# A change to a kernel

A Trainium2 kernel in Tile for eight cores. Each change is traced through the code before it is run; then its result is given, and at the end why.

## The inputs

From the reference program:

~~~python
kernel_name = 'mk_xattn_ffn_d2_seqx_r4_b75a77'
~~~

The reference program's inputs, by name, type and shape, before any split over the cores:

~~~text
x: bfloat16 [16, 256, 256]
ctx_1024: bfloat16 [16, 256, 256]
L0_ffn_gate_w: bfloat16 [256, 8]
L0_ffn_gate_b: bfloat16 [8]
L0_ffn_w1: bfloat16 [8, 256, 1024]
L0_ffn_b1: bfloat16 [8, 1024]
L0_ffn_w2: bfloat16 [8, 1024, 256]
L0_ffn_b2: bfloat16 [8, 256]
L1_xattn_w_q: bfloat16 [256, 256]
L1_xattn_w_kv: bfloat16 [512, 256]
L1_xattn_w_out: bfloat16 [256, 256]
L1_xattn_b_out: bfloat16 [256]
L1_ffn_w1: bfloat16 [1024, 256]
L1_ffn_b1: bfloat16 [1024]
L1_ffn_w2: bfloat16 [256, 1024]
L1_ffn_b2: bfloat16 [256]
~~~

## The kernel

This version passes the check below.

~~~python
import ml_dtypes
import numpy as np
from concourse import mybir
F32 = mybir.dt.float32
BF16 = mybir.dt.bfloat16
U32 = mybir.dt.uint32
F16 = mybir.dt.float16
ACTF = mybir.ActivationFunctionType
OP = mybir.AluOpType
AX = mybir.AxisListType
H, DK, D, E, FF, HID = 16, 16, 256, 8, 1024, 1024
EPS = 1e-5
def input_shard_spec():
    every = ("core_a", "core_b", "hbm")
    return {"x": (every, None, None), "ctx_1024": (every, None, None)}
def kernel(tc, ins, outs):
    nc = tc.nc
    V, S, G, T = nc.vector, nc.scalar, nc.gpsimd, nc.tensor
    out = outs[0]
    from contextlib import ExitStack
    with ExitStack() as stack, ExitStack() as stack2:
        cpool = stack.enter_context(tc.tile_pool(name="consts", bufs=1))
        wk = stack.enter_context(tc.tile_pool(name="work", bufs=2))
        ps = stack.enter_context(tc.psum_pool(name="psum", bufs=1))
        def const(shape, dt, name):
            return cpool.tile(shape, dt, name=name)
        xf = ins["x"][:, :, :].flatten_outer_dims()
        cf = ins["ctx_1024"][:, :, :].flatten_outer_dims()
        xsb = const([128, 4, D], BF16, "xsb")
        csb = const([128, 4, D], BF16, "csb")
        ctxT = const([128, 2, 512], BF16, "ctxT")
        wqT = const([128, 2, D], BF16, "wqT")
        wkvT = const([128, 2, 2 * D], BF16, "wkvT")
        woT = const([128, 2, D], BF16, "woT")
        w1fT = const([128, 2, HID], BF16, "w1fT")
        w2fT = const([128, 8, D], BF16, "w2fT")
        b1T = const([128, 1, 64], BF16, "b1T")
        par = (np.arange(128) // 16) % 2
        cst = np.concatenate([np.stack([1.0 - par, par], 1), np.tile(np.arange(8.0), (128, 1)),
                              np.full((128, 4), -0.5)], 1).astype(np.float32)
        cst_t = nc.inline_tensor(cst, name="c_misc")
        ident_t = nc.inline_tensor(np.eye(128).astype(ml_dtypes.bfloat16), name="c_ident")
        heads = np.arange(128) // 16
        same_t = nc.inline_tensor(np.concatenate([heads[:, None] == np.arange(8)[None], heads[:, None] == heads[None]],
                                                 1).astype(ml_dtypes.bfloat16), name="c_heads")
        same = const([128, 136], BF16, "same")
        cm = const([128, 14], F32, "cm")
        pmask, iota8, mhalf = cm[:, 0:2], cm[:, 2:10], cm[:, 10:14]
        identb = const([128, 128], BF16, "identb")
        gw = const([128, 2, E], BF16, "gw")
        gb = const([128, E], BF16, "gb")
        b2e = const([E, D], BF16, "b2e")
        bo = const([128, D], BF16, "bo")
        b2f = const([128, D], BF16, "b2f")
        b1f = const([128, HID], BF16, "b1f")
        w1_sb = [const([128, 2, FF], BF16, f"w1_{e}") for e in range(E)]
        w2_sb = [const([128, 8, D], BF16, f"w2_{e}") for e in range(E)]
        v0 = const([128, 4, H, 17], BF16, "v0")
        v1 = const([128, 4, H, 17], BF16, "v1")
        zero = const([128, 512], BF16, "zero")
        junk = const([128, 1], F32, "junk")
        ones = const([128, 512], BF16, "ones")
        def load_expert(e):
            nc.sync.dma_start(out=w1_sb[e][:], in_=ins["L0_ffn_w1"][e, :, :].rearrange("(c p) f -> p c f", p=128))
            nc.sync.dma_start(out=w2_sb[e][:], in_=ins["L0_ffn_w2"][e, :, :].rearrange("(c p) d -> p c d", p=128))
        def load_rows(q, dst, src, hb):
            q.dma_start(out=dst[:, 2 * hb:2 * hb + 2, :],
                        in_=src[hb * 256:(hb + 1) * 256, :].rearrange("(b p) d -> p b d", p=128))
        G.memset(bo[:], 0.0)
        G.memset(b1f[:], 0.0)
        load_rows(nc.sync, xsb, xf, 0)
        nc.sync.dma_start_transpose(out=ctxT[:], in_=cf)
        nc.scalar.dma_start(out=cm[:], in_=cst_t[:])
        nc.scalar.dma_start(out=identb[:], in_=ident_t[:])
        load_rows(nc.scalar, csb, cf, 0)
        load_rows(nc.scalar, xsb, xf, 1)
        load_rows(nc.scalar, csb, cf, 1)
        nc.sync.dma_start_transpose(out=wkvT[:], in_=ins["L1_xattn_w_kv"][:, :])
        nc.sync.dma_start_transpose(out=wqT[:], in_=ins["L1_xattn_w_q"][:, :])
        nc.scalar.dma_start(out=gw[:], in_=ins["L0_ffn_gate_w"][:, :].rearrange("(c p) e -> p c e", p=128))
        nc.scalar.dma_start(out=gb[:], in_=ins["L0_ffn_gate_b"][:].partition_broadcast(128))
        nc.sync.dma_start_transpose(out=b1T[:], in_=ins["L0_ffn_b1"][:, :].rearrange("e (c p) -> (e c) p", p=128))
        load_expert(0)
        load_expert(1)
        nc.sync.dma_start(out=same[:], in_=same_t[:])
        nc.sync.dma_start(out=b2e[:], in_=ins["L0_ffn_b2"][:, :])
        nc.sync.dma_start(out=bo[0:1, :], in_=ins["L1_xattn_b_out"][:].unsqueeze(0))
        nc.sync.dma_start(out=b2f[:], in_=ins["L1_ffn_b2"][:].partition_broadcast(128))
        nc.sync.dma_start(out=b1f[0:1, :], in_=ins["L1_ffn_b1"][:].unsqueeze(0))
        for e in range(2, E):
            load_expert(e)
        nc.sync.dma_start_transpose(out=woT[:], in_=ins["L1_xattn_w_out"][:, :])
        nc.sync.dma_start_transpose(out=w1fT[:], in_=ins["L1_ffn_w1"][:, :])
        nc.sync.dma_start_transpose(out=w2fT[:], in_=ins["L1_ffn_w2"][:, :])
        x1 = const([128, 4, D], F32, "x1")
        acc = const([128, 4, D], F32, "acc")
        x3 = x1
        send = [const([128, n, D], BF16, f"send{i}") for i, n in enumerate((2, 1, 1))]
        k1T = const([128, 2, 512], BF16, "k1T")
        w2q = const([128, 8, D], BF16, "w2q")
        bqh = const([128, D], F16, "bqh")
        b1c = const([128, 64], F32, "b1c")
        def mm(shape, dt=F32):
            return ps.tile(shape, dt, name="mm", tag="mm", bufs=2)
        def layernorm(src, nb, dst):
            st = wk.tile([128, nb, 6], F32, name="st", tag="st")
            mv = wk.tile([128, nb, 2], F32, name="mv", tag="mv")
            for i in range(nb):
                V.bn_stats(out=st[:, i, :], in_=src[:, i, :])
                V.bn_aggr(out=mv[:, i, :], in_=st[:, i, :])
            rs = wk.tile([128, nb], F32, name="rs", tag="rs")
            G.tensor_scalar(out=rs[:], in0=mv[:, :, 1], scalar1=EPS, scalar2=None, op0=OP.add)
            G.tensor_tensor(out=rs[:], in0=rs[:], in1=mhalf[:, :nb], op=OP.pow)
            for i in range(nb):
                V.tensor_scalar(out=dst[:, i, :], in0=src[:, i, :], scalar1=mv[:, i, 0:1], scalar2=rs[:, i:i + 1],
                                op0=OP.subtract, op1=OP.mult)
        def transposes(src, nb):
            t = mm([128, 1024], BF16)
            for c in range(2):
                for i in range(nb):
                    o = (c * nb + i) * 128
                    T.transpose(t[:, o:o + 128], src[:, i, c * 128:(c + 1) * 128], identb[:])
            return t[:, :2 * nb * 128].rearrange("p (c n) -> p c n", c=2)
        def masked(psrc, qm):
            for c in range(2):
                for k in range(2):
                    V.tensor_scalar(out=qm[c][:, k, :], in0=psrc[:, c, :], scalar1=pmask[:, k:k + 1],
                                    scalar2=None, op0=OP.mult)
        def warm(func):
            S.activation(out=junk[:], in_=pmask[:, 0:1], func=func)
        def qtiles(nq):
            return [wk.tile([128, 2, nq], BF16, name=f"qm{c}", tag=f"qm{c}") for c in range(2)]
        def quant43(src, dst, n, relu, X):
            u = wk.tile([128, n], F32, name="fq_u", tag="fqu")
            s = wk.tile([128, n], F32, name="fq_s", tag="fqs")
            q = wk.tile([128, n], BF16, name="fq_q", tag="fqq")
            mag = src
            if not relu:
                V.scalar_tensor_tensor(out=u[:], in0=src, scalar=-1.0, in1=src, op0=OP.mult, op1=OP.max)
                mag = u[:]
            V.tensor_scalar(out=u[:], in0=mag, scalar1=2.0 ** -6, scalar2=2.0 ** 20, op0=OP.max, op1=OP.mult)
            if relu:
                V.scalar_tensor_tensor(out=s[:], in0=src, scalar=0.0, in1=u[:], op0=OP.max, op1=OP.add)
            else:
                V.tensor_tensor(out=s[:], in0=src, in1=u[:], op=OP.add)
            X.tensor_tensor(out=q[:], in0=s[:], in1=u[:], op=OP.subtract)
            X.tensor_scalar(out=dst, in0=q[:], scalar1=2.0 ** 120, scalar2=2.0 ** -120, op0=OP.mult, op1=OP.mult)
        def attention(qm, kT, vaug, b0, nb, avs):
            nq = nb * 128
            kc, vb = (b0 // 2) * 256, (b0 // 2) * 2
            units = [(c, rp, kb) for c in range(2) for rp in range(2) for kb in range(2)]
            exs = {}
            def qk(u):
                c, rp, kb = units[u]
                sc = ps.tile([128, 2, 512], F32, name="sc", tag="sc", bufs=2)
                for j in range(2):
                    r = (2 * rp + j) * 32
                    T.matmul(sc[:, j, :2 * nq], lhsT=kT[r:r + 32, c, kc + kb * 128:kc + kb * 128 + 128],
                             rhs=qm[c][r:r + 32, :, :], start=True, stop=True)
                ex = wk.tile([128, 2, 512], BF16, name="ex", tag="ex", bufs=3)
                S.activation(out=ex[:, :, :2 * nq], in_=sc[:, :, :2 * nq], func=ACTF.Exp, scale=0.25)
                exs[u] = ex
            def av(u):
                c, rp, kb = units[u]
                ex = exs.pop(u)
                if u == 0:
                    for i in range(nb):
                        avs.append(ps.tile([128, H * 17], F32, name=f"av{i}", tag="av", bufs=2))
                for j in range(2):
                    for par in range(2):
                        h = c * 8 + (2 * rp + j) * 2 + par
                        for i in range(nb):
                            T.matmul(avs[i][:, h * 17:(h + 1) * 17],
                                     lhsT=ex[:, j, par * nq + i * 128:par * nq + (i + 1) * 128],
                                     rhs=vaug[:, vb + kb, h, :], start=(u == 0 and j == 0 and par == 0),
                                     stop=(u == 7 and j == 1 and par == 1), skip_group_check=True)
            return [(lambda u=u: qk(u), lambda u=u: av(u)) for u in range(8)]
        def safe_attention(qm, kT, vaug, b0, nb, avs):
            kc, vb = (b0 // 2) * 256, (b0 // 2) * 2
            def head(h):
                c, r = h // 8, (h % 8) // 2 * 32
                if h == 0:
                    for i in range(nb):
                        avs.append(ps.tile([128, H * 17], F32, name=f"sav{i}", tag="av", bufs=2))
                for i in range(nb):
                    sc = mm([128, 256])
                    T.matmul(sc[:], lhsT=qm[c][r:r + 32, h % 2, i * 128:(i + 1) * 128], rhs=kT[r:r + 32, c, kc:kc + 256],
                             start=True, stop=True)
                    nm = wk.tile([128, 1], F32, name="nm", tag="nm")
                    V.reduce_max(out=nm[:], in_=sc[:], axis=AX.X)
                    V.tensor_scalar(out=nm[:], in0=nm[:], scalar1=-0.25, scalar2=None, op0=OP.mult)
                    pr = wk.tile([128, 256], BF16, name="pr", tag="pr")
                    S.activation(out=pr[:], in_=sc[:], func=ACTF.Exp, scale=0.25, bias=nm[:])
                    t = ps.tile([128, 2, 128], BF16, name="spt", tag="sc", bufs=2)
                    for kb in range(2):
                        T.transpose(t[:, kb, :], pr[:, kb * 128:(kb + 1) * 128], identb[:])
                    pT = wk.tile([128, 2, 128], BF16, name="pT", tag="pT")
                    V.tensor_copy(out=pT[:], in_=t[:])
                    for kb in range(2):
                        T.matmul(avs[i][:, h * 17:(h + 1) * 17], lhsT=pT[:, kb, :], rhs=vaug[:, vb + kb, h, :],
                                 start=(h == 0 and kb == 0), stop=(h == H - 1 and kb == 1), skip_group_check=True)
            return [lambda h=h: head(h) for h in range(H)]
        def normalize(avs, dsts):
            rcs = []
            for av in avs:
                a = av[:].rearrange("p (h d) -> p h d", d=17)
                rcs.append(wk.tile([128, H, 1], F32, name="rc", tag="rc"))
                V.reciprocal(out=rcs[-1][:], in_=a[:, :, 16:17])
            for av, rc, dst in zip(avs, rcs, dsts):
                a = av[:].rearrange("p (h d) -> p h d", d=17)
                V.tensor_tensor(out=dst, in0=a[:, :, 0:16], in1=rc[:].to_broadcast([128, H, 16]), op=OP.mult)
        def attn0(g, attention=attention):
            b0, nb = 2 * g, 2
            xn = wk.tile([128, nb, D], BF16, name="xn", tag="xn")
            layernorm(xsb[:, b0:b0 + nb, :], nb, xn)
            qm = qtiles(nb * 128)
            avs = []
            def begin():
                masked(transposes(xn, nb), qm)
            def end():
                nrm = [wk.tile([128, H, 16], F32, name="nrm", tag="nrm") for _ in range(nb)]
                normalize(avs, [n[:] for n in nrm])
                for i in range(nb):
                    V.tensor_tensor(out=x1[:, b0 + i, :], in0=nrm[i][:].rearrange("p h d -> p (h d)"),
                                    in1=xsb[:, b0 + i, :], op=OP.add)
            return [begin], attention(qm, ctxT, v0, b0, nb, avs), [end]
        def prep_kv():
            def kstep(oc):
                p = ps.tile([128, 2, 512], F32, name="kp", tag="sc", bufs=2)[:, 0, :]
                for c in range(2):
                    T.matmul(p, lhsT=wkvT[:, c, oc * 128:(oc + 1) * 128], rhs=ctxT[:, c, :],
                             start=(c == 0), stop=(c == 1))
                S.activation(out=k1T[:, oc, :], in_=p, func=ACTF.Copy)
            def vstep(b):
                p = mm([128, D])
                for c in range(2):
                    T.matmul(p[:], lhsT=ctxT[:, c, b * 128:(b + 1) * 128], rhs=wkvT[:, c, D:],
                             start=(c == 0), stop=(c == 1))
                V.tensor_copy(out=v1[:, b, :, 0:16], in_=p[:].rearrange("p (h d) -> p h d", h=H))
            return [lambda: kstep(0), lambda: kstep(1)] + [lambda b=b: vstep(b) for b in range(4)]
        def prep_ffn():
            def small():
                V.tensor_copy(out=bqh[:], in_=b2f[:])
            def wstep(k):
                quant43(w2fT[:, 2 * k:2 * k + 2, :].rearrange("p j n -> p (j n)"),
                        w2q[:, 2 * k:2 * k + 2, :].rearrange("p j n -> p (j n)"), 512, False, (V, G)[k % 2])
            return [small] + [lambda k=k: wstep(k) for k in range(4)]
        def route(b0, nb):
            st = {}
            nq = nb * 128
            w = wk.tile([128, nb, E], F32, name="wr", tag="wr")
            xT = wk.tile([128, 2, nq], BF16, name="xT", tag="xT")
            def ln():
                xnf = wk.tile([128, nb, D], F32, name="xnf", tag="xnf", bufs=1)
                layernorm(x1[:, b0:b0 + nb, :], nb, xnf)
                st["hi"] = hi = wk.tile([128, nb, D], BF16, name="hi", tag="xn")
                st["lo"] = lo = wk.tile([128, nb, D], BF16, name="lo", tag="lo", bufs=1)
                V.tensor_copy(out=hi[:], in_=xnf[:])
                V.tensor_tensor(out=lo[:], in0=xnf[:], in1=hi[:], op=OP.subtract)
            def thi():
                V.tensor_copy(out=xT[:], in_=transposes(st["hi"], nb))
            def tlo():
                st["xTl"] = xTl = wk.tile([128, 2, nq], BF16, name="xTl", tag="xTl", bufs=1)
                V.tensor_copy(out=xTl[:], in_=transposes(st["lo"], nb))
            def logits():
                lgp = mm([128, nb, E])
                for i in range(nb):
                    k = 0
                    for src in (xT, st["xTl"]):
                        for c in range(2):
                            T.matmul(lgp[:, i, :], lhsT=src[:, c, i * 128:(i + 1) * 128], rhs=gw[:, c, :],
                                     start=(k == 0), stop=(k == 3))
                            k += 1
                lg = wk.tile([128, nb, E], F32, name="lg", tag="lg")
                V.tensor_tensor(out=lg[:], in0=lgp[:], in1=gb[:].unsqueeze(1).to_broadcast([128, nb, E]), op=OP.add)
                m1 = wk.tile([128, nb, 8], F32, name="m1", tag="m1")
                i1 = wk.tile([128, nb, 8], U32, name="i1", tag="i1")
                fi = wk.tile([128, nb, 2], F32, name="fi", tag="fi")
                oh = wk.tile([128, nb, E], F32, name="oh", tag="oh")
                for i in range(nb):
                    V.max(out=m1[:, i, :], in_=lg[:, i, :])
                    V.max_index(out=i1[:, i, :], in_max=m1[:, i, :], in_values=lg[:, i, :])
                V.tensor_copy(out=fi[:], in_=i1[:, :, 0:2])
                dd = wk.tile([128, nb], F32, name="dd", tag="dd")
                V.tensor_tensor(out=dd[:], in0=m1[:, :, 1], in1=m1[:, :, 0], op=OP.subtract)
                st["dd"], st["fi"], st["oh"] = dd, fi, oh
            def weights():
                dd, fi, oh = st["dd"], st["fi"], st["oh"]
                th = wk.tile([128, nb], F32, name="th", tag="th")
                S.activation(out=th[:], in_=dd[:], func=ACTF.Tanh, scale=0.5)
                w1c = wk.tile([128, nb], F32, name="w1c", tag="w1c")
                w2c = wk.tile([128, nb], F32, name="w2c", tag="w2c")
                V.tensor_scalar(out=w1c[:], in0=th[:], scalar1=-0.5, scalar2=0.5, op0=OP.mult, op1=OP.add)
                V.tensor_scalar(out=w2c[:], in0=th[:], scalar1=0.5, scalar2=0.5, op0=OP.mult, op1=OP.add)
                for i in range(nb):
                    V.tensor_scalar(out=oh[:, i, :], in0=iota8, scalar1=fi[:, i, 0:1], scalar2=w1c[:, i:i + 1],
                                    op0=OP.is_equal, op1=OP.mult)
                    V.tensor_scalar(out=w[:, i, :], in0=iota8, scalar1=fi[:, i, 1:2], scalar2=w2c[:, i:i + 1],
                                    op0=OP.is_equal, op1=OP.mult)
                V.tensor_tensor(out=w[:], in0=w[:], in1=oh[:], op=OP.add)
                st["wb"] = wb = wk.tile([128, nb, E], BF16, name="wb", tag="wb")
                V.tensor_copy(out=wb[:], in_=w[:])
            def bias():
                t = mm([128, 1024], BF16)
                for i in range(nb):
                    T.transpose(t[:E, i * 128:(i + 1) * 128], st["wb"][:, i, :], identb[:])
                st["wT"] = wT = wk.tile([E, nq], BF16, name="wT", tag="wT")
                V.tensor_copy(out=wT[:], in_=t[:E, :nq])
            def bias2():
                p = mm([128, nb, D])
                for i in range(nb):
                    T.matmul(p[:, i, :], lhsT=st["wT"][:, i * 128:(i + 1) * 128], rhs=b2e[:], start=True, stop=True)
                V.tensor_tensor(out=acc[:, b0:b0 + nb, :], in0=p[:], in1=acc[:, b0:b0 + nb, :], op=OP.add)
            return xT, w, [ln, thi, tlo, logits, weights], [bias, bias2]
        def moe(b0, nb, xT, w):
            nq = nb * 128
            hs = {}
            def stage1(e, t):
                if t == 0:
                    hs[e] = wk.tile([128, 8, nq], BF16, name="hT", tag="hT")
                p = ps.tile([128, 4, nq], F32, name="hp", tag="sc", bufs=2)
                for j in range(4):
                    fc = t * 4 + j
                    for c in range(2):
                        T.matmul(p[:, j, :], lhsT=w1_sb[e][:, c, fc * 128:(fc + 1) * 128], rhs=xT[:, c, :],
                                 start=(c == 0), stop=(c == 1))
                for j in range(4):
                    fc = t * 4 + j
                    S.activation(out=hs[e][:, fc, :], in_=p[:, j, :], func=ACTF.Gelu,
                                 bias=b1c[:, e * 8 + fc:e * 8 + fc + 1])
            def stage2(e, i):
                p = mm([128, D])
                for fc in range(8):
                    T.matmul(p[:], lhsT=hs[e][:, fc, i * 128:(i + 1) * 128], rhs=w2_sb[e][:, fc, :],
                             start=(fc == 0), stop=(fc == 7))
                V.scalar_tensor_tensor(out=acc[:, b0 + i, :], in0=p[:], scalar=w[:, i, e:e + 1],
                                       in1=(acc if e else x1)[:, b0 + i, :], op0=OP.mult, op1=OP.add)
            steps = []
            for e in range(E):
                for t in range(2):
                    steps.append(lambda e=e, t=t: stage1(e, t))
                    if e and (e < E - 1 or nb == 1):
                        if t < nb:
                            steps.append(lambda e=e, t=t: stage2(e - 1, t))
                    elif e and t:
                        steps.append(lambda e=e: stage2(e - 1, 0))
            steps.append(lambda: stage2(E - 1, 0))
            for e in (E - 2, E - 1):
                for i in range(1, nb):
                    steps.append(lambda e=e, i=i: stage2(e, i))
            return steps
        def attn1(b0, nb, attention=attention):
            nq = nb * 128
            qm = qtiles(nq)
            st = {}
            avs = []
            def ln():
                st["xn"] = xn = wk.tile([128, nb, D], BF16, name="xn2", tag="xn")
                layernorm(acc[:, b0:b0 + nb, :], nb, xn)
            def tr():
                st["xT"] = xT = wk.tile([128, 2, nq], BF16, name="x2T", tag="x2T", bufs=1)
                V.tensor_copy(out=xT[:], in_=transposes(st["xn"], nb))
            def q():
                p = mm([128, 2, nq])
                for oc in range(2):
                    for c in range(2):
                        T.matmul(p[:, oc, :], lhsT=wqT[:, c, oc * 128:(oc + 1) * 128], rhs=st["xT"][:, c, :],
                                 start=(c == 0), stop=(c == 1))
                masked(p[:], qm)
            def nrm():
                st["o"] = o = wk.tile([128, nb, D], BF16, name="o", tag="o")
                normalize(avs, [o[:, i, :].rearrange("p (h d) -> p h d", h=H) for i in range(nb)])
            def otr():
                st["oT"] = oT = wk.tile([128, 2, nq], BF16, name="oT", tag="oT", bufs=1)
                V.tensor_copy(out=oT[:], in_=transposes(st["o"], nb))
            def oproj():
                pp = mm([128, nb, D])
                for i in range(nb):
                    for c in range(2):
                        T.matmul(pp[:, i, :], lhsT=st["oT"][:, c, i * 128:(i + 1) * 128], rhs=woT[:, c, :],
                                 start=(c == 0), stop=False)
                    T.matmul(pp[:, i, :], lhsT=ones[:, :128], rhs=bo[:], start=False, stop=True)
                V.tensor_tensor(out=x3[:, b0:b0 + nb, :], in0=pp[:], in1=acc[:, b0:b0 + nb, :], op=OP.add)
            return [ln, tr, q], attention(qm, k1T, v1, b0, nb, avs), [nrm, otr, oproj]
        def ffn1(b0, nb, qeng, early=False):
            nq = nb * 128
            st = {}
            def ln():
                st["xn"] = xn = wk.tile([128, nb, D], BF16, name="xn3", tag="xn")
                layernorm(x3[:, b0:b0 + nb, :], nb, xn)
            def tr():
                st["xT"] = xT = wk.tile([128, 2, nq], BF16, name="x3T", tag="x3T", bufs=1)
                V.tensor_copy(out=xT[:], in_=transposes(st["xn"], nb))
            def up(t):
                if t == 0:
                    st["hq"] = wk.tile([128, 8, nq], BF16, name="hq", tag="hq")
                n = 512 // nq
                p = mm([128, n, nq])
                for j in range(n):
                    fc = t * n + j
                    for c in range(2):
                        T.matmul(p[:, j, :], lhsT=w1fT[:, c, fc * 128:(fc + 1) * 128], rhs=st["xT"][:, c, :],
                                 start=(c == 0), stop=False)
                    T.matmul(p[:, j, :], lhsT=b1f[:, fc * 128:(fc + 1) * 128], rhs=ones[:, :nq], start=False, stop=True)
                quant43(p[:].rearrange("p j n -> p (j n)"),
                        st["hq"][:, t * n:(t + 1) * n, :].rearrange("p j n -> p (j n)"), 512, True, qeng(t))
            def bias8():
                st["p8"] = [ps.tile([128, 4, nq], F32, name="p8", tag="sc", bufs=2) for _ in range(2)]
                for fc in range(8):
                    T.matmul(st["p8"][fc // 4][:, fc % 4, :], lhsT=b1f[:, fc * 128:(fc + 1) * 128], rhs=ones[:, :nq], start=(fc % 4 == 0),
                             stop=False, skip_group_check=True)
            def up8(t):
                if t == 0:
                    st["hq"] = wk.tile([128, 8, nq], BF16, name="hq", tag="hq")
                p = st["p8"][t]
                for fc in range(4 * t, 4 * t + 4):
                    for c in range(2):
                        T.matmul(p[:, fc % 4, :], lhsT=w1fT[:, c, fc * 128:(fc + 1) * 128], rhs=st["xT"][:, c, :],
                                 start=False, stop=(fc % 4 == 3 and c == 1), skip_group_check=True)
                quant43(p[:].rearrange("p j n -> p (j n)"),
                        st["hq"][:, 4 * t:4 * t + 4, :].rearrange("p j n -> p (j n)"), 512, True, qeng(t))
            def down(i):
                p = mm([128, D])
                for fc in range(8):
                    T.matmul(p[:], lhsT=st["hq"][:, fc, i * 128:(i + 1) * 128], rhs=w2q[:, fc, :],
                             start=(fc == 0), stop=(fc == 7))
                y = wk.tile([128, D], F16, name="y", tag="y")
                V.tensor_tensor(out=y[:], in0=p[:], in1=bqh[:], op=OP.add)
                V.tensor_tensor(out=send[max(b0 - 1, 0)][:, i, :], in0=y[:], in1=x3[:, b0 + i, :], op=OP.add)
            return [ln, tr], ([bias8] + [lambda t=t: up8(t) for t in range(2)] if early else
                              [lambda t=t: up(t) for t in range(nq // 64)]), [lambda i=i: down(i) for i in range(nb)]
        def run(steps):
            for f in steps:
                f()
        def place(main, at):
            for k, f in enumerate(main):
                for h in at.pop(k, []):
                    h()
                f()
            for k in sorted(at):
                run(at[k])
        def pipe(units, ahead=2):
            steps = [u[0] for u in units[:ahead]]
            for k, u in enumerate(units):
                if k + ahead < len(units):
                    steps.append(units[k + ahead][0])
                steps.append(u[1])
            return steps
        gstat = const([128, 3], BF16, "gstat")
        gvf = const([128, 16], BF16, "gvf")
        gall = const([128, 8, 16], BF16, "gall")
        gint = const([128, 1], mybir.dt.int32, "gint")
        def guard():
            st = {}
            def squares(j):
                st[j] = sq = wk.tile([128, 2, 512], BF16, name="sq", tag="ex", bufs=3)
                G.tensor_tensor(out=sq[:], in0=(ctxT, k1T)[j][:], in1=(ctxT, k1T)[j][:], op=OP.mult)
            def norms(j, c):
                if j == 0 and c == 0:
                    st["n"] = wk.tile([8, 4], F32, name="gn", tag="gn", bufs=1)
                p = mm([8, 512])
                T.matmul(p[:], lhsT=same[:, 0:8], rhs=st[j][:, c, :], start=True, stop=True)
                V.reduce_max(out=st["n"][:, 2 * j + c:2 * j + c + 1], in_=p[:], axis=AX.X)
            def gram():
                p = mm([128, 2, 128])
                for oc in range(2):
                    for c in range(2):
                        T.matmul(p[:, oc, :], lhsT=wqT[:, c, oc * 128:(oc + 1) * 128],
                                 rhs=wqT[:, c, oc * 128:(oc + 1) * 128], start=(c == 0), stop=(c == 1))
                st["g"] = gm = wk.tile([128, 2, 128], BF16, name="gm", tag="gm", bufs=1)
                for oc in range(2):
                    V.tensor_tensor(out=gm[:, oc, :], in0=p[:, oc, :], in1=same[:, 8:136], op=OP.mult)
            def gram2():
                p = mm([128, 2, 128])
                for oc in range(2):
                    T.matmul(p[:, oc, :], lhsT=st["g"][:, oc, :], rhs=st["g"][:, oc, :], start=True, stop=True)
                ab = wk.tile([128, 2, 128], F32, name="gab", tag="gab", bufs=1)
                V.tensor_copy(out=ab[:], in_=p[:])
                V.scalar_tensor_tensor(out=ab[:], in0=ab[:], scalar=-1.0, in1=ab[:], op0=OP.mult, op1=OP.max)
                r = wk.tile([128, 2], F32, name="gr", tag="gr", bufs=1)
                V.reduce_sum(out=r[:], in_=ab[:], axis=AX.X)
                V.tensor_tensor(out=gstat[:, 0:1], in0=r[:, 0:1], in1=r[:, 1:2], op=OP.max)
            def rows():
                n = st["n"][:].rearrange("p (j c) -> p j c", c=2)
                V.tensor_tensor(out=gstat[0:8, 1:3], in0=n[:, :, 0], in1=n[:, :, 1], op=OP.max)
                p = mm([1, 3, 128])
                for j in range(3):
                    T.matmul(p[:, j, :], lhsT=gstat[:, j:j + 1], rhs=identb[:], start=True, stop=True)
                m = wk.tile([1, 3], F32, name="gm3", tag="gm3", bufs=1)
                V.reduce_max(out=m[:], in_=p[:], axis=AX.X)
                V.tensor_tensor(out=m[:, 0:1], in0=m[:, 0:1], in1=m[:, 2:3], op=OP.mult)
                V.tensor_tensor(out=m[:, 0:1], in0=m[:, 0:1], in1=m[:, 2:3], op=OP.mult)
                V.tensor_scalar(out=m[:, 0:1], in0=m[:, 0:1], scalar1=9e4, scalar2=None, op0=OP.is_le)
                V.tensor_scalar(out=m[:, 1:2], in0=m[:, 1:2], scalar1=300.0, scalar2=m[:, 0:1], op0=OP.is_le,
                                op1=OP.mult)
                st["v"] = v = wk.tile([1, 16], BF16, name="gv", tag="gv", bufs=1)
                V.tensor_scalar(out=v[:], in0=m[:, 1:2].to_broadcast([1, 16]), scalar1=-1.0, scalar2=1.0, op0=OP.mult,
                                op1=OP.add)
            def spread():
                p = mm([128, 16])
                T.matmul(p[:], lhsT=ones[0:1, 0:128], rhs=st["v"][:], start=True, stop=True)
                V.tensor_copy(out=gvf[:], in_=p[:])
                with tc.collective(replica_groups=[list(range(8))], shared_outs=[gall[:]], sems=1) as g:
                    inc = g.remote_dma_broadcast_einops(gall[:], gvf[:], remote_sem=g.sems[0], repeat="R p f -> S p R f")
                    g.wait_inc(g.sems[0], inc, acquire=[gall[:]])
            def flag():
                m = wk.tile([128, 1], F32, name="gf", tag="gf", bufs=1)
                V.reduce_max(out=m[:], in_=gall[:].rearrange("p r f -> p (r f)"), axis=AX.X)
                V.tensor_copy(out=gint[:], in_=m[:])
            return ([lambda: squares(0), lambda: squares(1), gram] + [lambda c=c: norms(0, c) for c in range(2)] + [gram2]
                    + [lambda c=c: norms(1, c) for c in range(2)] + [rows, spread, flag])
        def redo():
            for g in range(2):
                a, m, e = attn0(g, safe_attention)
                run(a + m + e)
                xT, w, ra, rb = route(2 * g, 2)
                run(ra + moe(2 * g, 2, xT, w) + rb)
                a, m, e = attn1(2 * g, 2, safe_attention)
                run(a + m + e)
                for b0, nb in ([(0, 2)], [(2, 1), (3, 1)])[g]:
                    a, u, d = ffn1(b0, nb, lambda t: V)
                    run(a + u + d)
            with tc.collective(replica_groups=[list(range(8))], shared_outs=[e[:] for e in every], sems=3) as cc:
                for k in range(3):
                    gather(cc, k)
        pieces = [(0, 2), (2, 1), (3, 1)]
        every = [const([128, 8, nb, D], BF16, f"every{b0}") for b0, nb in pieces]
        of = out[:, :, :].flatten_outer_dims().rearrange("(r b p) d -> p r b d", p=128, b=4)
        def gather(cc, k):
            b0, nb = pieces[k]
            inc = cc.remote_dma_broadcast_einops(every[k][:].rearrange("p r b d -> p r (b d)"),
                                                 send[k][:].rearrange("p b d -> p (b d)"), remote_sem=cc.sems[k],
                                                 repeat="R p f -> S p R f")
            cc.wait_inc(cc.sems[k], inc, acquire=[every[k][:]])
            for i in range(nb):
                for h in range(2):
                    q = nc.scalar if k == 2 and h else nc.sync
                    q.dma_start(out=of[:, 4 * h:4 * h + 4, b0 + i], in_=every[k][:, 4 * h:4 * h + 4, i])
        def start():
            V.memset(zero[:], 0.0)
            V.memset(ones[:], 1.0)
            G.memset(gstat[:], 0.0)
            G.memset(v0[:, :, :, 16:17], 1.0)
            p = mm([128, 512])
            for _ in range(9):
                T.matmul(p[:], lhsT=zero[:, 0:128], rhs=zero[:], start=True, stop=True)
        def vcopy(g):
            c4 = csb[:, 2 * g:2 * g + 2, :].rearrange("p b (h d) -> p b h d", h=H)
            if g == 0:
                S.activation(out=v0[:, 0:2, :, 0:16], in_=c4, func=ACTF.Copy)
            else:
                G.tensor_copy(out=v0[:, 2:4, :, 0:16], in_=c4)
        with tc.manual_schedule(engines={mybir.EngineType.PE, mybir.EngineType.Activation,
                                         mybir.EngineType.Pool}):
            with tc.manual_schedule(engines={mybir.EngineType.DVE}):
                start()
                kv = prep_kv()
                run(kv[:2])
                a0b, a0m, a0e = attn0(0)
                vcopy(0)
                run(a0b)
                a1b, a1m, a1e = attn0(1)
                vcopy(1)
                G.memset(v1[:, :, :, 16:17], 1.0)
                xT0, w0, r0a, r0b = route(0, 2)
                place(pipe(a0m + a1m), {
                    2: kv[2:4], 8: a1b, 18: a0e, 20: r0a[:1], 30: r0a[1:2]})
            warm(ACTF.Gelu)
            V.tensor_copy(out=b1c[:], in_=b1T[:, 0, :])
            run(a1e)
            xT1, w1_, r1a, r1b = route(2, 2)
            pf = prep_ffn()
            gd = guard()
            gd[0]()
            gd[1]()
            m0 = moe(0, 2, xT0, w0)
            m1 = moe(2, 2, xT1, w1_)
            place(m0, {1: r0a[2:3], 2: r0a[3:4], 3: r0a[4:], 5: r1a[:1], 7: r0b[:1], 8: r0b[1:], 9: r1a[1:2], 10: r1a[2:3], 11: r1a[3:4], 12: r1a[4:],
                       17: r1b[:1], 19: kv[4:5], 21: kv[5:],
                       13: pf[:1], 14: pf[1:2], 16: pf[2:3], 18: pf[3:4], 20: pf[4:5], 22: gd[2:3], 23: gd[3:4], 24: gd[4:5],
                       25: gd[5:6], 26: gd[6:7], 27: gd[7:8], 28: gd[8:9], 29: gd[9:10]})
            q0b, q0m, q0e = attn1(0, 2)
            f0a, f0u, f0d = ffn1(0, 2, lambda t: (V, G)[t % 2])
            q0b[0]()
            cc = stack2.enter_context(tc.collective(replica_groups=[list(range(8))], shared_outs=[e[:] for e in every],
                                                    sems=3))
            t = [attn1(b, 1) for b in (2, 3)]
            m1[0]()
            aq = pipe(q0m)
            place(m1[1:], {5: q0b[1:2], 7: q0b[2:3], 8: [r1b[1], lambda: warm(ACTF.Exp)] + aq[:2], 9: aq[2:] + q0e[:1], 11: q0e[1:2],
                           13: q0e[2:3] + f0a[:1], 16: f0a[1:2], 17: f0u[:1], 18: f0u[1:2], 20: f0u[2:3], 21: f0u[3:4],
                           len(m1) - 3: [lambda: warm(ACTF.Exp), t[0][0][0]]})
            f = [ffn1(2, 1, lambda t: V), ffn1(3, 1, lambda t: (G, V)[t], True)]
            run(f0d[:1])
            t[0][0][1]()
            run(f0d[1:])
            t[0][0][2]()
            t[1][0][0]()
            gather(cc, 0)
            place(pipe(t[0][1] + t[1][1]), {
                6: t[1][0][1:2], 8: t[1][0][2:3], 18: t[0][2][:1], 21: t[0][2][1:2], 23: t[0][2][2:3] + f[0][0][:1],
                29: f[0][0][1:2], 31: f[0][1][:1]})
            dp = ps.tile([128, 128], F32, name="dp", tag="av", bufs=2)
            def dummy(n):
                for _ in range(n):
                    T.matmul(dp[:], lhsT=zero[:, 0:128], rhs=zero[:, 0:128], start=True, stop=True)
            with tc.high_priority():
                t[1][2][0]()
            f[1][1][0]()
            with tc.high_priority():
                t[1][2][1]()
            dummy(4)
            with tc.high_priority():
                t[1][2][2]()
                f[1][0][0]()
            run(f[0][1][1:])
            dummy(12)
            with tc.high_priority():
                f[1][0][1]()
                dummy(4)
                run(f[1][1][1:])
            run(f[0][2])
            gather(cc, 1)
            dummy(12)
            with tc.high_priority():
                run(f[1][2])
            gather(cc, 2)
            stack2.close()
            gd[10]()
        with tc.If(nc.values_load(gint[0:1, 0:1], min_val=0, max_val=1)):
            redo()
~~~

## The check

Each version is built for the chip and then run in the instruction-level simulator with its race detector on. The run must end, and the outputs must be finite and agree with the reference within bounds. A version can fail by a data race, a semaphore race, a deadlock, NaN or inf, wrong values, a read of memory that it has not written, or a refusal by the build. The simulator fills memory that was never written with NaN and refuses most reads of bytes that still belong to an earlier tile. Tile gives a tile its slot at its first write; tiles of one tag take their slots in the order in which the code first writes them, while other ready work may be reordered; a deadlock over slots is found when the kernel is built.

## Change 1, to the kernel above

~~~diff
--- before.py
+++ after.py
@@ -59,6 +59,7 @@
         v1 = const([128, 4, H, 17], BF16, "v1")
         zero = const([128, 512], BF16, "zero")
         junk = const([128, 1], F32, "junk")
+        low = const([128, 1], F32, "low")
         ones = const([128, 512], BF16, "ones")
         def load_expert(e):
             nc.sync.dma_start(out=w1_sb[e][:], in_=ins["L0_ffn_w1"][e, :, :].rearrange("(c p) f -> p c f", p=128))
@@ -129,22 +130,30 @@
         def warm(func):
             S.activation(out=junk[:], in_=pmask[:, 0:1], func=func)
         def qtiles(nq):
-            return [wk.tile([128, 2, nq], BF16, name=f"qm{c}", tag=f"qm{c}") for c in range(2)]
+            return [wk.tile([128, 2, nq], BF16, name=f"qm{c}", tag=f"qm{c}", bufs=3) for c in range(2)]
         def quant43(src, dst, n, relu, X):
-            u = wk.tile([128, n], F32, name="fq_u", tag="fqu")
-            s = wk.tile([128, n], F32, name="fq_s", tag="fqs")
+            u = wk.tile([128, n], F32, name="fq_u", tag="fqu", bufs=3)
+            s = wk.tile([128, n], F32, name="fq_s", tag="fqs", bufs=3)
             q = wk.tile([128, n], BF16, name="fq_q", tag="fqq")
+            if X is S:
+                S.activation(out=u[:], in_=src, func=ACTF.Relu, scale=2.0 ** 20, bias=low[:])
+                V.scalar_tensor_tensor(out=s[:], in0=u[:], scalar=2.0 ** 14, in1=src, op0=OP.add, op1=OP.add)
+                V.scalar_tensor_tensor(out=q[:], in0=s[:], scalar=2.0 ** 14, in1=u[:], op0=OP.subtract,
+                                       op1=OP.subtract)
+                V.tensor_scalar(out=dst, in0=q[:], scalar1=0.0, scalar2=2.0 ** 120, op0=OP.max, op1=OP.mult)
+                return
             mag = src
             if not relu:
                 V.scalar_tensor_tensor(out=u[:], in0=src, scalar=-1.0, in1=src, op0=OP.mult, op1=OP.max)
                 mag = u[:]
             V.tensor_scalar(out=u[:], in0=mag, scalar1=2.0 ** -6, scalar2=2.0 ** 20, op0=OP.max, op1=OP.mult)
+            V.tensor_tensor(out=s[:], in0=src, in1=u[:], op=OP.add)
+            X.tensor_tensor(out=q[:], in0=s[:], in1=u[:], op=OP.subtract)
             if relu:
-                V.scalar_tensor_tensor(out=s[:], in0=src, scalar=0.0, in1=u[:], op0=OP.max, op1=OP.add)
+                X.tensor_scalar(out=dst, in0=q[:], scalar1=0.0, scalar2=2.0 ** 120, op0=OP.max, op1=OP.mult)
             else:
-                V.tensor_tensor(out=s[:], in0=src, in1=u[:], op=OP.add)
-            X.tensor_tensor(out=q[:], in0=s[:], in1=u[:], op=OP.subtract)
-            X.tensor_scalar(out=dst, in0=q[:], scalar1=2.0 ** 120, scalar2=2.0 ** -120, op0=OP.mult, op1=OP.mult)
+                X.tensor_scalar(out=q[:], in0=q[:], scalar1=2.0 ** 120, scalar2=2.0 ** -115, op0=OP.mult, op1=OP.mult)
+                X.tensor_scalar(out=dst, in0=q[:], scalar1=2.0 ** -115, scalar2=None, op0=OP.mult)
         def attention(qm, kT, vaug, b0, nb, avs):
             nq = nb * 128
             kc, vb = (b0 // 2) * 256, (b0 // 2) * 2
@@ -355,10 +364,10 @@
             st = {}
             avs = []
             def ln():
-                st["xn"] = xn = wk.tile([128, nb, D], BF16, name="xn2", tag="xn")
+                st["xn"] = xn = wk.tile([128, nb, D], BF16, name="xn2", tag="xn2", bufs=2)
                 layernorm(acc[:, b0:b0 + nb, :], nb, xn)
             def tr():
-                st["xT"] = xT = wk.tile([128, 2, nq], BF16, name="x2T", tag="x2T", bufs=1)
+                st["xT"] = xT = wk.tile([128, 2, nq], BF16, name="x2T", tag="x2T", bufs=2)
                 V.tensor_copy(out=xT[:], in_=transposes(st["xn"], nb))
             def q():
                 p = mm([128, 2, nq])
@@ -371,7 +380,7 @@
                 st["o"] = o = wk.tile([128, nb, D], BF16, name="o", tag="o")
                 normalize(avs, [o[:, i, :].rearrange("p (h d) -> p h d", h=H) for i in range(nb)])
             def otr():
-                st["oT"] = oT = wk.tile([128, 2, nq], BF16, name="oT", tag="oT", bufs=1)
+                st["oT"] = oT = wk.tile([128, 2, nq], BF16, name="oT", tag="oT", bufs=2)
                 V.tensor_copy(out=oT[:], in_=transposes(st["o"], nb))
             def oproj():
                 pp = mm([128, nb, D])
@@ -386,14 +395,14 @@
             nq = nb * 128
             st = {}
             def ln():
-                st["xn"] = xn = wk.tile([128, nb, D], BF16, name="xn3", tag="xn")
+                st["xn"] = xn = wk.tile([128, nb, D], BF16, name="xn3", tag="xn3", bufs=2)
                 layernorm(x3[:, b0:b0 + nb, :], nb, xn)
             def tr():
-                st["xT"] = xT = wk.tile([128, 2, nq], BF16, name="x3T", tag="x3T", bufs=1)
+                st["xT"] = xT = wk.tile([128, 2, nq], BF16, name="x3T", tag="x3T", bufs=3)
                 V.tensor_copy(out=xT[:], in_=transposes(st["xn"], nb))
             def up(t):
                 if t == 0:
-                    st["hq"] = wk.tile([128, 8, nq], BF16, name="hq", tag="hq")
+                    st["hq"] = wk.tile([128, 8, nq], BF16, name="hq", tag=f"hq{nb}", bufs=3 - nb)
                 n = 512 // nq
                 p = mm([128, n, nq])
                 for j in range(n):
@@ -411,7 +420,7 @@
                              stop=False, skip_group_check=True)
             def up8(t):
                 if t == 0:
-                    st["hq"] = wk.tile([128, 8, nq], BF16, name="hq", tag="hq")
+                    st["hq"] = wk.tile([128, 8, nq], BF16, name="hq", tag=f"hq{nb}", bufs=3 - nb)
                 p = st["p8"][t]
                 for fc in range(4 * t, 4 * t + 4):
                     for c in range(2):
@@ -425,15 +434,17 @@
                     T.matmul(p[:], lhsT=st["hq"][:, fc, i * 128:(i + 1) * 128], rhs=w2q[:, fc, :],
                              start=(fc == 0), stop=(fc == 7))
                 y = wk.tile([128, D], F16, name="y", tag="y")
-                V.tensor_tensor(out=y[:], in0=p[:], in1=bqh[:], op=OP.add)
+                V.scalar_tensor_tensor(out=y[:], in0=p[:], scalar=2.0 ** -10, in1=bqh[:], op0=OP.mult, op1=OP.add)
                 V.tensor_tensor(out=send[max(b0 - 1, 0)][:, i, :], in0=y[:], in1=x3[:, b0 + i, :], op=OP.add)
             return [ln, tr], ([bias8] + [lambda t=t: up8(t) for t in range(2)] if early else
                               [lambda t=t: up(t) for t in range(nq // 64)]), [lambda i=i: down(i) for i in range(nb)]
         def run(steps):
             for f in steps:
                 f()
-        def place(main, at):
+        def place(main, at, first=0):
             for k, f in enumerate(main):
+                if k < first:
+                    continue
                 for h in at.pop(k, []):
                     h()
                 f()
@@ -453,14 +464,19 @@
         def guard():
             st = {}
             def squares(j):
-                st[j] = sq = wk.tile([128, 2, 512], BF16, name="sq", tag="ex", bufs=3)
-                G.tensor_tensor(out=sq[:], in0=(ctxT, k1T)[j][:], in1=(ctxT, k1T)[j][:], op=OP.mult)
-            def norms(j, c):
-                if j == 0 and c == 0:
-                    st["n"] = wk.tile([8, 4], F32, name="gn", tag="gn", bufs=1)
+                st[j] = sq = wk.tile([128, 1024], BF16, name="sq", tag="ex", bufs=3)
+                k = (csb, k1T)[j][:].rearrange("p a b -> p (a b)")
+                G.tensor_tensor(out=sq[:], in0=k, in1=k, op=OP.mult)
+            def norms0():
+                n = wk.tile([128, 64], F32, name="gn0", tag="gn0", bufs=1)
+                V.reduce_sum(out=n[:], in_=st[0][:].rearrange("p (h d) -> p h d", d=16), axis=AX.X)
+                V.reduce_max(out=gstat[:, 1:2], in_=n[:], axis=AX.X)
+            def norms1(c):
+                if c == 0:
+                    st["n"] = wk.tile([8, 2], F32, name="gn", tag="gn", bufs=1)
                 p = mm([8, 512])
-                T.matmul(p[:], lhsT=same[:, 0:8], rhs=st[j][:, c, :], start=True, stop=True)
-                V.reduce_max(out=st["n"][:, 2 * j + c:2 * j + c + 1], in_=p[:], axis=AX.X)
+                T.matmul(p[:], lhsT=same[:, 0:8], rhs=st[1][:, c * 512:(c + 1) * 512], start=True, stop=True)
+                V.reduce_max(out=st["n"][:, c:c + 1], in_=p[:], axis=AX.X)
             def gram():
                 p = mm([128, 2, 128])
                 for oc in range(2):
@@ -481,8 +497,7 @@
                 V.reduce_sum(out=r[:], in_=ab[:], axis=AX.X)
                 V.tensor_tensor(out=gstat[:, 0:1], in0=r[:, 0:1], in1=r[:, 1:2], op=OP.max)
             def rows():
-                n = st["n"][:].rearrange("p (j c) -> p j c", c=2)
-                V.tensor_tensor(out=gstat[0:8, 1:3], in0=n[:, :, 0], in1=n[:, :, 1], op=OP.max)
+                V.reduce_max(out=gstat[0:8, 2:3], in_=st["n"][:], axis=AX.X)
                 p = mm([1, 3, 128])
                 for j in range(3):
                     T.matmul(p[:, j, :], lhsT=gstat[:, j:j + 1], rhs=identb[:], start=True, stop=True)
@@ -500,15 +515,14 @@
                 p = mm([128, 16])
                 T.matmul(p[:], lhsT=ones[0:1, 0:128], rhs=st["v"][:], start=True, stop=True)
                 V.tensor_copy(out=gvf[:], in_=p[:])
-                with tc.collective(replica_groups=[list(range(8))], shared_outs=[gall[:]], sems=1) as g:
-                    inc = g.remote_dma_broadcast_einops(gall[:], gvf[:], remote_sem=g.sems[0], repeat="R p f -> S p R f")
-                    g.wait_inc(g.sems[0], inc, acquire=[gall[:]])
+                inc = cc.remote_dma_broadcast_einops(gall[:], gvf[:], remote_sem=cc.sems[3], repeat="R p f -> S p R f")
+                cc.wait_inc(cc.sems[3], inc, acquire=[gall[:]])
             def flag():
                 m = wk.tile([128, 1], F32, name="gf", tag="gf", bufs=1)
                 V.reduce_max(out=m[:], in_=gall[:].rearrange("p r f -> p (r f)"), axis=AX.X)
                 V.tensor_copy(out=gint[:], in_=m[:])
-            return ([lambda: squares(0), lambda: squares(1), gram] + [lambda c=c: norms(0, c) for c in range(2)] + [gram2]
-                    + [lambda c=c: norms(1, c) for c in range(2)] + [rows, spread, flag])
+            return [lambda: squares(0), lambda: squares(1), norms0, gram, gram2, lambda: norms1(0), lambda: norms1(1), rows,
+                    spread, flag]
         def redo():
             for g in range(2):
                 a, m, e = attn0(g, safe_attention)
@@ -539,6 +553,7 @@
         def start():
             V.memset(zero[:], 0.0)
             V.memset(ones[:], 1.0)
+            G.memset(low[:], -2.0 ** 14)
             G.memset(gstat[:], 0.0)
             G.memset(v0[:, :, :, 16:17], 1.0)
             p = mm([128, 512])
@@ -575,57 +590,49 @@
             gd[1]()
             m0 = moe(0, 2, xT0, w0)
             m1 = moe(2, 2, xT1, w1_)
-            place(m0, {1: r0a[2:3], 2: r0a[3:4], 3: r0a[4:], 5: r1a[:1], 7: r0b[:1], 8: r0b[1:], 9: r1a[1:2], 10: r1a[2:3], 11: r1a[3:4], 12: r1a[4:],
-                       17: r1b[:1], 19: kv[4:5], 21: kv[5:],
-                       13: pf[:1], 14: pf[1:2], 16: pf[2:3], 18: pf[3:4], 20: pf[4:5], 22: gd[2:3], 23: gd[3:4], 24: gd[4:5],
-                       25: gd[5:6], 26: gd[6:7], 27: gd[7:8], 28: gd[8:9], 29: gd[9:10]})
+            place(m0, {1: r0a[2:3], 2: r0a[3:4], 3: r0a[4:], 5: r1a[:1], 7: r0b[:1], 8: r0b[1:], 9: r1a[1:2],
+                       10: r1a[2:3], 11: r1a[3:4], 12: r1a[4:], 17: r1b[:1], 19: kv[4:5], 21: kv[5:],
+                       13: pf[:1], 14: pf[1:2], 16: pf[2:3], 18: pf[3:4], 20: pf[4:5], 22: gd[2:3], 25: gd[3:4],
+                       28: gd[4:5]})
             q0b, q0m, q0e = attn1(0, 2)
             f0a, f0u, f0d = ffn1(0, 2, lambda t: (V, G)[t % 2])
+            t = [attn1(b, 1) for b in (2, 3)]
+            f = [ffn1(2, 1, lambda t: G), ffn1(3, 1, lambda t: S, True)]
             q0b[0]()
-            cc = stack2.enter_context(tc.collective(replica_groups=[list(range(8))], shared_outs=[e[:] for e in every],
-                                                    sems=3))
-            t = [attn1(b, 1) for b in (2, 3)]
+            cc = stack2.enter_context(tc.collective(replica_groups=[list(range(8))], shared_outs=[e[:] for e in every + [gall]],
+                                                    sems=4))
             m1[0]()
-            aq = pipe(q0m)
-            place(m1[1:], {5: q0b[1:2], 7: q0b[2:3], 8: [r1b[1], lambda: warm(ACTF.Exp)] + aq[:2], 9: aq[2:] + q0e[:1], 11: q0e[1:2],
-                           13: q0e[2:3] + f0a[:1], 16: f0a[1:2], 17: f0u[:1], 18: f0u[1:2], 20: f0u[2:3], 21: f0u[3:4],
-                           len(m1) - 3: [lambda: warm(ACTF.Exp), t[0][0][0]]})
-            f = [ffn1(2, 1, lambda t: V), ffn1(3, 1, lambda t: (G, V)[t], True)]
-            run(f0d[:1])
-            t[0][0][1]()
-            run(f0d[1:])
-            t[0][0][2]()
+            n = len(m1) - 1
+            units = pipe(q0m + t[0][1] + t[1][1])
+            place(m1[1:], {5: q0b[1:2], 7: q0b[2:3], 8: [r1b[1]], 11: gd[5:6], 14: gd[6:7], 17: gd[7:8], 22: gd[8:9],
+                           n - 3: [lambda: warm(ACTF.Exp)] + units[:2], n - 2: t[0][0][:1]})
             t[1][0][0]()
-            gather(cc, 0)
-            place(pipe(t[0][1] + t[1][1]), {
-                6: t[1][0][1:2], 8: t[1][0][2:3], 18: t[0][2][:1], 21: t[0][2][1:2], 23: t[0][2][2:3] + f[0][0][:1],
-                29: f[0][0][1:2], 31: f[0][1][:1]})
+            place(units, {8: t[0][0][1:2], 10: t[0][0][2:3], 12: t[1][0][1:2], 14: t[1][0][2:3],
+                          18: q0e[:1], 22: q0e[1:2], 24: q0e[2:3] + f0a[:1], 34: t[0][2][:1], 35: f0a[1:2], 36: f0u[:1],
+                          38: t[0][2][1:2], 40: t[0][2][2:3] + f[0][0][:1]}, 2)
             dp = ps.tile([128, 128], F32, name="dp", tag="av", bufs=2)
             def dummy(n):
                 for _ in range(n):
                     T.matmul(dp[:], lhsT=zero[:, 0:128], rhs=zero[:, 0:128], start=True, stop=True)
-            with tc.high_priority():
-                t[1][2][0]()
+            t[1][2][0]()
             f[1][1][0]()
-            with tc.high_priority():
-                t[1][2][1]()
-            dummy(4)
-            with tc.high_priority():
-                t[1][2][2]()
-                f[1][0][0]()
-            run(f[0][1][1:])
-            dummy(12)
-            with tc.high_priority():
-                f[1][0][1]()
-                dummy(4)
-                run(f[1][1][1:])
+            f0u[1]()
+            t[1][2][1]()
+            f[0][0][1]()
+            t[1][2][2]()
+            f[1][0][0]()
+            run(f0u[2:])
+            f[0][1][0]()
+            f[1][0][1]()
+            run(f[1][1][1:])
+            f[0][1][1]()
+            run(f0d)
+            gather(cc, 0)
             run(f[0][2])
             gather(cc, 1)
-            dummy(12)
-            with tc.high_priority():
-                run(f[1][2])
+            run(f[1][2])
             gather(cc, 2)
             stack2.close()
-            gd[10]()
+            gd[9]()
         with tc.If(nc.values_load(gint[0:1, 0:1], min_val=0, max_val=1)):
             redo()
~~~

### Trace

1. Hunks in order.
- New const `low` [128,1] F32.
- `qm0`/`qm1` go to three slots, `fqu`/`fqs` to three.
- `quant43` gains an `X is S` branch, its relu result carries 2^120, and its weight result is rescaled.
- Tags `xn2`, `xn3`, `x2T`, `oT`, `x3T`, `hq1`/`hq2` are split or widened.
- `down` multiplies by 2^-10.
- `place` gets `first`.
- `guard` uses `csb` for the first norm, has ten steps, and its broadcast moves into `cc` on `sems[3]`.
- `start` fills `low`.
- The tail is reordered: one pipe of 24 units; `dummy` is no longer called.

2. Scales in `quant43`. The relu path on V or G stores `max(q,0)*2^120` in `hq`. The weight path forms q·2^120·2^-115 = q·2^5 in bf16, then ·2^-115, so `w2q` holds q·2^-110. The product is 2^10·h·w, and `down` applies `scalar=2.0 ** -10`. The smallest weight step, 2^-9, becomes 2^-119, above the bf16 normal floor of 2^-126. Hidden values below 256 stay below 2^128, the same overflow point as the old multiply. `redo` uses the same `w2q` and the same `down`, so it agrees.

3. Negative inputs on the relu path: `s = src + u` now lacks the max. With src = -5, u = 2^14, and q is about -5; `scalar1=0.0 ... op0=OP.max` makes it zero. Positive inputs take the same sum as before.

4. The S branch. `u = Relu(2^20*src - 2^14)`. For src = 1.3, 2^20·src is a multiple of 2^-3, and subtracting 2^14 stays on that grid, so u is exact; the Trainium skill gives scale and bias as one fused multiply-add with a single rounding. Then u + 2^14 is exact and adding src rounds at 2^-3, as on V. `(s - 2^14) - u` is exact. For src under 2^-6, u = 0 and s = 2^14 + src rounds at 2^-9, the old floor. For negative src, q is negative and the max removes it. Values agree. Does Relu itself add error? The skill lists it at the smallest budget and as filler in every table set, so neither accuracy nor a missing table is a problem.

5. Operands of that branch. ScalarE reads PSUM `p8`; `low` is written by `G.memset(low[:], -2.0 ** 14)` in `start`, long before. V rereads `src` only after u, since it takes `in0=u[:]`, so the two readers of the bank are ordered. The first V op has one PSUM input. With `X` = G, the operands are `s`, `u`, `q` and `hq` or `w2q`, all SBUF, so GpSimd never touches PSUM.

6. Guard shapes. `csb` [128,4,256] flattens to 1024 and `k1T` [128,2,512] also to 1024. `norms0` reduces 64 groups of 16 (4 blocks × 16 heads) to [128,64], then the max into `gstat[:, 1:2]`. That is the squared norm of each row and head, the quantity the old matmul gave through `ctxT`. `norms1(c)` reads columns c·512 on, matching chunk c. `rows` writes `gstat[0:8, 2:3]`; the remaining partitions hold the memset zero. Column 0 still comes from `gram2`. The sum's output is F32; only a max goes out in bf16, which accumulates nothing. The builder's own check for that is not printed.

7. Guard indices. The list is squares, squares, norms0, gram, gram2, norms1, norms1, rows, spread, flag. m0 runs 2, 3, 4; m1 runs 5, 6, 7, 8; the end runs `gd[9]`. All ten run, in order. Is `cc` bound at `spread`? It is assigned before `m1[0]()`, and `redo` has its own `cc`. `sems=4` covers index 3, each index has one broadcast, and `gall` is in `shared_outs` with `acquire=[gall[:]]` before `flag`. Every core issues in the same order. How the collective lowers is not printed.

8. `ex` slots: sq0 and sq1 hold two of three. m1 has 2+24+3+1+2 = 32 steps, n = 31. norms1 run at 11 and 14; `units[:2]` come at 28. Both squares are released first in code order.

9. The pipe. 24 units give 48 steps: qk(k+2) at 2+2k, av(k) at 3+2k through k = 21, then 46 and 47. `place(..., 2)` skips the two steps already run.
- q0's av tiles take both `av` slots; its last av is step 17, `q0e[:1]` precedes 18, and unit 8 takes a slot at 19.
- t0's last av is step 33, its nrm precedes 34, and t1 takes the other slot at 35.
- `qm`: t0's q is at 10, its first qk (unit 8) at 14; t1's q at 14, unit 16's qk at 30. Three slots hold q0, t0 and t1.

10. Reads of `acc`. `m1[1:][28]` is stage2(7,0), and t0's ln precedes 29, so block 2 is complete; bias2 at 8 comes after stage2(0,·) at m1 indices 3 and 5. t1's ln follows the whole of m1. Exp is warmed at 28, after the last Gelu stage at m1 index 27.

11. Tail slots. `xn3`: f0 ln at 24, tr at 35, f[0] ln at 40, its tr before f[1]'s ln; two slots suffice. `x3T`: three live, three slots. `hq2` has one user, `hq1` two users in two slots. `o`: q0's is consumed at 22, t1's nrm comes later. `p8` takes both `sc` slots only after every qk, and no later `sc` tile precedes `up8`. `f0u[:1]`, `f0u[1]`, `f0u[2:]` cover four; each gather follows its downs. In every ring the last use of the older tile in a slot precedes the new write to that slot in code, so no cycle forms.

12. Unused tile: `dp` is created but `dummy` is never called. A slot comes at first write, so it takes none.

13. Space. Constants come to about 128.5 KB (65.5 for the experts, 16.4 for `every`); work tiles to about 74 KB: qm 6,144, quant 14,336, ex 6,144, hT 8,192, hq 8,192, and the rest. About 202.6 KB against about 212,800 bytes leaves some 10 KB.

14. Weighing. No printed line yields a fault. The riskiest new access is the remote write of `gall` inside the shared `cc`, closed by `cc.wait_inc(cc.sems[3], inc, acquire=[gall[:]])`; next is the rescaled quantizer, closed by the 2^-10 in `down`. Residual risk lies in the unprinted builder checks on the bf16 max and the collective. The forecast is a pass.

Verdict before the run: it passes the check (chance of passing: 77 in 100).

### Result

The version passed the check.

## Why change 1 passed

A near version deadlocked:

~~~text
concourse.bass_interp.DeadlockException: Deadlock detected!
Tile x3T_2029 (needed by I-2033, InstTensorCopy from kernel.py::402) is waiting for a slot of tag 'x3T' (without tag= or offset=, a tile's tag is its name) of pool 'work' (bufs=1); all of that tag's slots are held by x3T_1961.
If the tiles on a line above must be live at the same time, raise bufs= for their tag or give some of them another tag.
Core 0, ins I-2035, InstMatmult from kernel.py::427 deadlocked waiting for instruction I-2033, InstTensorCopy from kernel.py::402 to complete in instruction I-2035
[cut]
~~~

From that version to this one:

~~~diff
--- before.py
+++ after.py
@@ -365,8 +365,8 @@
             avs = []
             def ln():
-                st["xn"] = xn = wk.tile([128, nb, D], BF16, name="xn2", tag="xn")
+                st["xn"] = xn = wk.tile([128, nb, D], BF16, name="xn2", tag="xn2", bufs=2)
                 layernorm(acc[:, b0:b0 + nb, :], nb, xn)
             def tr():
-                st["xT"] = xT = wk.tile([128, 2, nq], BF16, name="x2T", tag="x2T", bufs=1)
+                st["xT"] = xT = wk.tile([128, 2, nq], BF16, name="x2T", tag="x2T", bufs=2)
                 V.tensor_copy(out=xT[:], in_=transposes(st["xn"], nb))
             def q():
@@ -381,5 +381,5 @@
                 normalize(avs, [o[:, i, :].rearrange("p (h d) -> p h d", h=H) for i in range(nb)])
             def otr():
-                st["oT"] = oT = wk.tile([128, 2, nq], BF16, name="oT", tag="oT", bufs=1)
+                st["oT"] = oT = wk.tile([128, 2, nq], BF16, name="oT", tag="oT", bufs=2)
                 V.tensor_copy(out=oT[:], in_=transposes(st["o"], nb))
             def oproj():
@@ -396,12 +396,12 @@
             st = {}
             def ln():
-                st["xn"] = xn = wk.tile([128, nb, D], BF16, name="xn3", tag="xn")
+                st["xn"] = xn = wk.tile([128, nb, D], BF16, name="xn3", tag="xn3", bufs=2)
                 layernorm(x3[:, b0:b0 + nb, :], nb, xn)
             def tr():
-                st["xT"] = xT = wk.tile([128, 2, nq], BF16, name="x3T", tag="x3T", bufs=1)
+                st["xT"] = xT = wk.tile([128, 2, nq], BF16, name="x3T", tag="x3T", bufs=3)
                 V.tensor_copy(out=xT[:], in_=transposes(st["xn"], nb))
             def up(t):
                 if t == 0:
-                    st["hq"] = wk.tile([128, 8, nq], BF16, name="hq", tag="hq")
+                    st["hq"] = wk.tile([128, 8, nq], BF16, name="hq", tag=f"hq{nb}", bufs=3 - nb)
                 n = 512 // nq
                 p = mm([128, n, nq])
@@ -421,5 +421,5 @@
             def up8(t):
                 if t == 0:
-                    st["hq"] = wk.tile([128, 8, nq], BF16, name="hq", tag="hq")
+                    st["hq"] = wk.tile([128, 8, nq], BF16, name="hq", tag=f"hq{nb}", bufs=3 - nb)
                 p = st["p8"][t]
                 for fc in range(4 * t, 4 * t + 4):
~~~

It could most easily have broken at the transposed inputs of the final FFN. PE instructions keep code order under `tc.manual_schedule`, and the tail runs `f[0][0][1]()`, `run(f0u[2:])`, `f[0][1][0]()`, `f[1][0][1]()`, `run(f[1][1][1:])`, `f[0][1][1]()`. So `f[1]`'s `x3T` is written while `f[0][1][1]`, the last reader of `f[0]`'s, is still queued behind `up8`.

The line that keeps it right is `name="x3T", tag="x3T", bufs=3`: f0, f[0] and f[1] each get a slot.

The near version had `bufs=1`. Its message names x3T_2029, needed by copy I-2033, with the only slot held by x3T_1961, and matmul I-2035 waiting for I-2033. By the hunk headers, line 402 is the copy in `tr` of `ffn1` and line 427 is the matmul of `up8`, which only `f[1]` runs. So x3T_2029 is `f[1]`'s, x3T_1961 is the tile written before it, `f[0]`'s, and I-2035 is an `up8` matmul on x3T_2029. The holder is released only after `f[0][1][1]`, which stands behind that matmul on PE, so the cycle closes. The message shows the slot still held; the rule behind it is Tile's, that a tile is released only after all accesses to it.

In the kernel before the change one slot was enough: `run(f[0][1][1:])` stood before `f[1][0][1]()`. The near version also shared the `xn` and `hq` tags; the printed part of its message names only `x3T`, and whether those tags would deadlock by themselves was not run.

The trace in hindsight. The forecast was right. Step 11 looked at the deciding tag: "three slots" is more than enough, and the lack of a second slot stopped the near version. It did not walk the order `f[1][0][1]`, `up8`, `f[0][1][1]`, which makes a second slot necessary.

One count is false: step 11 has three `x3T` tiles live, but the last reader of f0's stands in `run(f0u[2:])`, before `f[1][0][1]()`, so in code order at most two are live at once. The error is harmless, since three slots cover two. The other recounts agree: m1 has 32 steps, the pipe 48, the constants are about 128.5 KB and the work tiles about 74 KB.

Steps 6 and 7 left the bf16 maximum check and the collective's lowering open; the pass settles both for the checker, and says nothing about the chip.

To carry over. When a change interleaves two instances of a helper on an engine kept in code order, check for each tag whether the older tile's last reader is issued after an instruction that needs the newer tile; if it is, the tag needs a slot for each.
